# Tail and PE order of the gated FFN tiles: last output piece stored in two parts, weight-flip PSUM banks reassigned, gate-weight flip moved inside the third combined product

A Trainium2 kernel in raw Bass, reviewed for correctness before it was run.

## The reference

~~~python
import numpy as np
import jax
import jax.numpy as jnp
def _softmax(x, axis=-1):
    return jax.nn.softmax(x, axis=axis)
def _gelu(x):
    return jax.nn.gelu(x, approximate=True)
def _silu(x):
    return jax.nn.silu(x)
def _sigmoid(x):
    return jax.nn.sigmoid(x)
def _layernorm(x, axis=-1, eps=1e-05):
    m = jnp.mean(x, axis=axis, keepdims=True)
    v = jnp.var(x, axis=axis, keepdims=True)
    return (x - m) / jnp.sqrt(v + eps)
def _scatter_add(tgt, idx, src, axis=0):
    return tgt.at[idx].add(src)
def _segment_sum(src, seg, n):
    return jax.ops.segment_sum(src, seg, n)
kernel_name = 'mk_flamingo_gated_d1_seqx_r4_0bcec6'
def setup_inputs(seed: int=0):
    np.random.seed(seed)
    _w = jnp.asarray
    def _rec_inputs():
        import jax
        import jax.numpy as jnp
        _rk = jax.random.key(seed)
        x = -0.000125 + 0.9999 * jax.random.normal(jax.random.fold_in(_rk, 1), (2, 512, 1024), jnp.float32)
        _lenS = 512 - jax.random.randint(jax.random.fold_in(_rk, 7), (2,), 0, max(1, 512 // 4) + 1, jnp.int32)
        _lenS2 = 1024 - jax.random.randint(jax.random.fold_in(_rk, 8), (2,), 0, max(1, 1024 // 4) + 1, jnp.int32)
        _ctx_4096P = jax.random.normal(jax.random.fold_in(_rk, 11), (2, 16, 1024), jnp.float32)
        _ctx_4096c = jax.random.dirichlet(jax.random.fold_in(_rk, 511), 0.3 * jnp.ones((16,), jnp.float32), (2, 1024))
        _ctx_4096t = jnp.einsum('bsk,bkd->bsd', _ctx_4096c, _ctx_4096P)
        _ctx_4096t = _ctx_4096t * jax.lax.rsqrt(jnp.mean(jnp.square(_ctx_4096t)) + 1e-12) * 0.953939
        ctx_4096 = -5.72187e-05 + 0.999849 * (_ctx_4096t + 0.3 * jax.random.normal(jax.random.fold_in(_rk, 611), (2, 1024, 1024), jnp.float32))
        _g = jax.random.normal(jax.random.fold_in(_rk, 9001), (2, 1), jnp.float32)
        _g = jnp.sign(_g) * jnp.maximum(jnp.abs(_g), 1.0) + (_g == 0) * 1.0
        g_xattn = _g[0]
        g_ffn = _g[1]
        return (x, ctx_4096, g_xattn, g_ffn)
    x, ctx_4096, g_xattn, g_ffn = _rec_inputs()
    def _L0_xattn_setup():
        import jax, jax.numpy as jnp
        import numpy as np
        QMIN = 0.0
        QMAX = 255.0
        def fake_quant(x, scale, zp):
            s = scale.reshape(())
            z = zp.reshape(())
            q = jnp.clip(jnp.round(x / s + z), QMIN, QMAX)
            return (q - z) * s
        key = jax.random.key(seed)
        k1, k2 = jax.random.split(key)
        B, M, K, N = (4, 512, 1024, 1024)
        x1 = jax.random.normal(k1, (B, M, K), dtype=jnp.float32)
        x2 = jax.random.normal(k2, (B, K, N), dtype=jnp.float32)
        x1_scale = jnp.full((1,), 8.0 / 255.0, dtype=jnp.float32)
        x1_zp = jnp.full((1,), 128.0, dtype=jnp.float32)
        x2_scale = jnp.full((1,), 8.0 / 255.0, dtype=jnp.float32)
        x2_zp = jnp.full((1,), 128.0, dtype=jnp.float32)
        return {'x1': x1, 'x2': x2, 'x1_scale': x1_scale, 'x1_zp': x1_zp, 'x2_scale': x2_scale, 'x2_zp': x2_zp}
    _L0_xattn_all = _L0_xattn_setup()
    _L0_xattn_in = {k: v for k, v in _L0_xattn_all.items() if k in ('x1_scale', 'x1_zp', 'x2_scale', 'x2_zp')}
    del _L0_xattn_all
    def _L0_ffn_setup():
        import jax, jax.numpy as jnp
        import numpy as np
        B, S, D, O, E, R = (4, 512, 1024, 1024, 8, 16)
        SCALING = 32.0 / 16.0
        MAX_THRESHOLD = 0.125
        key = jax.random.key(seed)
        ks = jax.random.split(key, 8)
        return {'x': jax.random.normal(ks[0], (B, S, D), jnp.float32), 'W_base': jax.random.normal(ks[1], (O, D), jnp.float32) * (1.0 / np.sqrt(D)), 'b_base': jax.random.normal(ks[2], (O,), jnp.float32) * 0.02, 'W_gate': jax.random.normal(ks[3], (E, D), jnp.float32) * (1.0 / np.sqrt(D)), 'W_thr': jax.random.normal(ks[4], (D,), jnp.float32) * (1.0 / np.sqrt(D)), 'b_thr': jax.random.normal(ks[5], (1,), jnp.float32) * 0.02, 'A_w': jax.random.normal(ks[6], (E, R, D), jnp.float32) * (1.0 / np.sqrt(D)), 'B_w': jax.random.normal(ks[7], (E, O, R), jnp.float32) * (1.0 / np.sqrt(R))}
    _L0_ffn_all = _L0_ffn_setup()
    _L0_ffn_in = {k: v for k, v in _L0_ffn_all.items() if k in ('W_base', 'b_base', 'W_gate', 'W_thr', 'b_thr', 'A_w', 'B_w')}
    del _L0_ffn_all
    return {'x': x, 'ctx_4096': ctx_4096, 'g_xattn': g_xattn, 'g_ffn': g_ffn, 'L0_xattn_x1_scale': _L0_xattn_in['x1_scale'], 'L0_xattn_x1_zp': _L0_xattn_in['x1_zp'], 'L0_xattn_x2_scale': _L0_xattn_in['x2_scale'], 'L0_xattn_x2_zp': _L0_xattn_in['x2_zp'], 'L0_ffn_W_base': _L0_ffn_in['W_base'], 'L0_ffn_b_base': _L0_ffn_in['b_base'], 'L0_ffn_W_gate': _L0_ffn_in['W_gate'], 'L0_ffn_W_thr': _L0_ffn_in['W_thr'], 'L0_ffn_b_thr': _L0_ffn_in['b_thr'], 'L0_ffn_A_w': _L0_ffn_in['A_w'], 'L0_ffn_B_w': _L0_ffn_in['B_w']}
def reference(x, ctx_4096, g_xattn, g_ffn, L0_xattn_x1_scale, L0_xattn_x1_zp, L0_xattn_x2_scale, L0_xattn_x2_zp, L0_ffn_W_base, L0_ffn_b_base, L0_ffn_W_gate, L0_ffn_W_thr, L0_ffn_b_thr, L0_ffn_A_w, L0_ffn_B_w):
    import jax
    import jax.numpy as jnp
    def _L0_xattn_ref(x1, x2, x1_scale, x1_zp, x2_scale, x2_zp):
        import jax, jax.numpy as jnp
        import numpy as np
        QMIN = 0.0
        QMAX = 255.0
        def fake_quant(x, scale, zp):
            s = scale.reshape(())
            z = zp.reshape(())
            q = jnp.clip(jnp.round(x / s + z), QMIN, QMAX)
            return (q - z) * s
        q1 = fake_quant(x1, x1_scale, x1_zp)
        q2 = fake_quant(x2, x2_scale, x2_zp)
        return jnp.matmul(q1, q2)
    def _L0_ffn_ref(x, W_base, b_base, W_gate, W_thr, b_thr, A_w, B_w):
        import jax, jax.numpy as jnp
        import numpy as np
        B, S, D, O, E, R = (4, 512, 1024, 1024, 8, 16)
        SCALING = 32.0 / 16.0
        MAX_THRESHOLD = 0.125
        base = jnp.einsum('bsd,od->bso', x, W_base) + b_base
        xf = x.reshape(-1, D)
        gate = jax.nn.softmax(xf @ W_gate.T, axis=-1)
        thr = jax.nn.sigmoid(xf @ W_thr + b_thr[0]) * MAX_THRESHOLD
        adapted = gate - thr[:, None]
        selected = (adapted >= 0).astype(x.dtype)
        w = adapted * selected
        wsum = jnp.sum(w, axis=-1, keepdims=True)
        wsum = jnp.where(wsum == 0, jnp.ones_like(wsum), wsum)
        w = w / wsum
        h = jnp.einsum('nd,erd->ner', xf, A_w)
        moe = jnp.einsum('ner,ne,eor->no', h, w, B_w) * SCALING
        return base + moe.reshape(base.shape)
    x = x + jnp.tanh(g_xattn[0]) * _L0_xattn_ref(_layernorm(x, axis=-1), ctx_4096, L0_xattn_x1_scale, L0_xattn_x1_zp, L0_xattn_x2_scale, L0_xattn_x2_zp)
    x = x + jnp.tanh(g_ffn[0]) * _L0_ffn_ref(_layernorm(x, axis=-1), L0_ffn_W_base, L0_ffn_b_base, L0_ffn_W_gate, L0_ffn_W_thr, L0_ffn_b_thr, L0_ffn_A_w, L0_ffn_B_w)
    return x
_drawn_inputs = setup_inputs
def setup_inputs(seed=0):
    import zlib
    import numpy as np
    out = dict(_drawn_inputs(seed))
    spreads = {}
    factors = {'L0_ffn_b_base': 62.626, 'L0_ffn_W_thr': 24.161}
    for name, (base, spread) in spreads.items():
        noise = np.random.default_rng([zlib.crc32(name.encode()), seed]).standard_normal(out[name].shape)
        drawn = base * np.exp(spread * noise) if base else spread * noise
        out[name] = jnp.asarray(drawn.astype(out[name].dtype))
    for name, factor in factors.items():
        out[name] = (out[name] * factor).astype(out[name].dtype)
    return out
~~~

## The kernel before

This version passed the check below.

Parts that the change does not touch are left out, as marked.

~~~python
from contextlib import ExitStack
import concourse.bass as bass
from concourse import mybir
F32 = mybir.dt.float32
F32R = mybir.dt.float32r
BF16 = mybir.dt.bfloat16
FP16 = mybir.dt.float16
U16 = mybir.dt.uint16
U8 = mybir.dt.uint8
ALU = mybir.AluOpType
ACT = mybir.ActivationFunctionType
AX = mybir.AxisListType
P = 128
CENTRE = 128.0
EPS = 1e-5
SCALING = 2.0
MAX_THRESHOLD = 0.125
def gated_block(nc, x, ctx_in, g_x, g_f, x1_scale, x1_zp, x2_scale, x2_zp,
                W_base, b_base, W_gate, W_thr, b_thr, A_w, B_w, out):
    B, S, D = x.shape
    O = W_base.shape[0]
    E, R, _ = A_w.shape
    assert E * R == P and O == D
    KT = D // P
    MT = S // P
    T = B * MT
    H = 512
    NH = D // H
    KH = KT // NH
    CPH = KT // 2
    CPB = NH * CPH
    G = P + E + 1
    GP = G + G % 2
    WC = GP + O
    NP = 3
    step = -(-WC // (2 * NP)) * 2
    piece = [(i * step, min((i + 1) * step, WC)) for i in range(NP)]
    outp = [(max(GP - a, 0), max(a - GP, 0), b - max(a, GP)) for a, b in piece]
    NS = 6
    NW = 2
    NU = 3
    A1_AFTER = 3
    WH = O // P // NH
    OWN_W = 4
    chunks = [("A", 0), ("gates", 0)] + [("W", o) for o in range(OWN_W)] + [("B", 0)]
    chunks += [("ctx", c) for c in range(CPB, B * CPB)]
    slot_of = {key: n % NS for n, key in enumerate(chunks)}
    turn_of = {key: n // NS + 1 for n, key in enumerate(chunks)}
    by_dma = [t for t in range(T) if t > MT]
    early = [("A", 0, 0), ("A", 0, 1), ("gates", 0, 0)] + [("W", o, i) for o in range(2) for i in range(NH)]
    late = [("W", o, i) for o in range(2, O // P) for i in range(NH)] + [("B", 0, 0), ("B", 0, 1)]
    flips = [("q1", t) for t in range(MT)] + [("rows", 0), ("cols", 0, 0), ("cols", 0, 1)] + early
    flips += [("ln", 0, 0), ("ln", 0, 1)] + late[:3]
    for t in range(T):
        if t == A1_AFTER:
            flips += [("cols", 1, 0), ("cols", 1, 1)]
        if t == 0:
            flips += late[3:12]
        if t + 1 < T and t + 1 not in by_dma:
            flips += [("ln", t + 1, 0), ("ln", t + 1, 1)]
        flips += [("hw", t, 0)]
        if t == 0:
            flips += late[12:]
    flip_no = {key: n for n, key in enumerate(flips)}
    flip_bank_of, before_in_bank, last_in_bank = {}, {}, {}
    n_alternate = 0
    for n, key in enumerate(flips):
        if key in early:
            i = (5, 0, 7, 6, 5, 0, 6)[early.index(key)]
        elif key == ("rows", 0):
            i = 2
        elif key in late:
            i = (5, 3, 7, 4, 5, 3, 4, 5, 3, 4, 5, 3, 4, 5)[late.index(key)]
        else:
            i = 6 + n_alternate % 2
            n_alternate += 1
        flip_bank_of[key] = i
        before_in_bank[key] = last_in_bank.get(i)
        last_in_bank[i] = key
    copies = [k for k in flips if k[0] == "q1"]
    col_sums = [k for k in flips if k[0] == "cols"]
    reads = [k for k in flips if k[0] not in ("q1", "rows", "cols")]
    split_keys = reads
    copy_no = {key: n for n, key in enumerate(copies)}
    read_no = {key: n for n, key in enumerate(reads)}
    split_no = {key: n for n, key in enumerate(split_keys)}
    col_adds = [(0, 0, 1), (0, 1, 1), (0, 0, 2), (0, 0, 3), (0, 1, 2), (0, 1, 3)]
    col_adds += [(1, 1, 0), (1, 1, 1), (1, 1, 2), (1, 0, 0), (1, 1, 3), (1, 0, 1), (1, 0, 2), (1, 0, 3)]
    own_col_adds = [(0, 0, 0), (0, 1, 0)]
    es = ExitStack()
    with es:
        def sb(name, shape, dt=F32):
            return es.enter_context(nc.sbuf_tensor(name, shape, dt))
        def sem(name):
            return es.enter_context(nc.semaphore(name))
        xs = sb("xs", [P, T, D])
        q2 = sb("q2", [P, KT, D], BF16)
        ring = sb("ring", [P, NS, 2 * H])
        work = sb("work", [P, NW, D])
        q1u = sb("q1u", [P, 2, D], U8)
        q2u = sb("q2u", [P, NU, 2 * H], U8)
        q1 = sb("q1", [P, 2, D], BF16)
        q1T = sb("q1T", [P, KT, S], BF16)
        WTh = sb("WTh", [P, KT, WC], F32R)
        hw = sb("hw", [P, P])
        hwTh = sb("hwTh", [P, P], F32R)
# ... lines 107 to 112 left out
        ones_h = sb("ones_h", [P, P], FP16)
        colacc = sb("colacc", [P, NH, H], FP16)
        mhalf = sb("mhalf", [P, 1])
        prm = sb("prm", [P, 8])
# ... lines 117 to 120 left out
        rt = sb("rt", [P, T])
        gt = sb("gt", [P, 2, 64])
        with nc.sbuf_tensor("landing", [P, KT * WC + 2 * O + 4 * D], F32) as landing:
            pass
        WTl = sb("WTl", [P, KT, WC], F32R)
        BTh = sb("BTh", [P, O], F32R)
        BTl = sb("BTl", [P, O], F32R)
        lnTh = sb("lnTh", [P, 2, D], F32R)
        lnTl = sb("lnTl", [P, 2, D], F32R)
        after_WTl = KT * WC
        own_home = {("ctx", c): landing[:, c * WC + GP:c * WC + GP + 2 * H] for c in range(CPB)}
        own_home["W", OWN_W] = landing[:, after_WTl:after_WTl + D]
        own_home["W", OWN_W + 1] = landing[:, after_WTl + O:after_WTl + O + D]
        own_home["W", OWN_W + 2] = landing[:, after_WTl + 2 * O + D:after_WTl + 2 * O + 2 * D]
        own_home["W", OWN_W + 3] = landing[:, after_WTl + 2 * O + 3 * D:after_WTl + 2 * O + 4 * D]
        halves = ring[:, 3, :].bitcast(U16)
        halvesT = ring[:, 4, :].bitcast(U16).rearrange("p (b t) -> p b t", t=P)
        lnT = ring[:, 5, :]
        def home(key):
            return own_home[key] if key in own_home else ring[:, slot_of[key], :]
        bank = [es.enter_context(nc.psum_tensor(f"bank{i}", [P, H], F32)) for i in range(8)]
        S1, Z1, S2, Z2, GX, GF, BT_ = [prm[:, i:i + 1] for i in range(7)]
        prow = rt[0:1, :]
        ones_row = gt[0:1, :, :].rearrange("p a b -> p (a b)")
        (R1, R2, TGX, TGF, SS, CA, D1, D1C, RROW, BROW, NBT, Z1D, D2,
         ) = [con[:, i:i + 1] for i in range(13)]
        s_scales = sem("s_scales")
        s_param = sem("s_param")
        s_recip = sem("s_recip")
        s_bias = sem("s_bias")
        ones_ready = sem("ones_ready")
        scales_spread = sem("scales_spread")
        scales_copied = sem("scales_copied")
        params_spread = sem("params_spread")
        s_prm = sem("s_prm")
        x_loaded = [sem(f"x_loaded{t}") for t in range(T)]
        own_loaded = {key: sem(f"own_loaded_{key[0]}{key[1]}") for key in own_home}
# ... lines 158 to 177 left out
        prod_ready = sem("prod_ready")
        x1_part = sem("x1_part")
        cols_scaled = sem("cols_scaled")
        cols_added = sem("cols_added")
# ... lines 182 to 193 left out
        b_regrouped = sem("b_regrouped")
        base_part = sem("base_part")
        xb_ready = sem("xb_ready")
        out_part = sem("out_part")
        gates_loaded = sem("gates_loaded")
        s_stored = sem("s_stored")
# ... lines 200 to 215 left out
        def _(sp):
            def load_x(t):
                b, m = t // MT, t % MT
                sp.dma_start(xs[:, t, :], x[b, m * P:(m + 1) * P, :]).then_inc(x_loaded[t], 16)
            def load_own(key):
                dst, src = source(key)
                sp.dma_start(dst, src).then_inc(own_loaded[key], 16)
            def load(n):
                key = chunks[n]
                if n >= NS:
                    old = chunks[n - NS]
                    if old[0] == "ctx":
                        sp.wait_ge(ctx_affine, old[1] + 1)
                    elif old[0] == "B":
                        sp.wait_ge(b_regrouped, 1)
                    else:
                        last = (old[0], old[1], 0 if old[0] == "gates" else 1)
                        sp.wait_ge(flipped, flip_no[last] + 1)
                s = slot_of[key]
                if key[0] == "gates":
                    sp.dma_start(ring[0:E, s, :], W_gate).then_inc(slot_loaded[s], 16)
                    sp.dma_start(ring[E:E + 1, s, :], W_thr.rearrange("(a d) -> a d", a=1)).then_inc(gates_loaded, 16)
                else:
                    dst, src = source(key)
                    sp.dma_start(dst, src).then_inc(slot_loaded[s], 16)
            def transpose_ln(t):
                n = by_dma.index(t)
                sp.wait_ge(ln_halved, n + 1)
                if n:
                    sp.wait_ge(ln_joined, n)
                sp.dma_start(halvesT, halves, transpose=True).then_inc(ln_transposed[t], 16)
            def transpose_q1(t):
                m = t % MT
                sp.wait_ge(q1_ready, t + 1)
                if m == 0:
                    sp.wait_ge(prod_ready, NH * MT)
                sp.dma_start(q1T[:, :, m * P:(m + 1) * P], q1[:, t % 2, :], transpose=True).then_inc(q1_transposed[m], 16)
            for t in range(MT):
                load_x(t)
# ... lines 255 to 262 left out
            load(NS)
            sp.dma_start(tb[:, :], b_base.rearrange("(a d) -> a d", a=1).to_broadcast([P, O])).then_inc(s_bias, 16)
            load_x(MT + 2)
            load_x(MT + 3)
            for n in range(NS + 1, len(chunks)):
                load(n)
            for t in range(T):
                b, m = t // MT, t % MT
                if t < T - 1:
                    sp.wait_ge(out_part, NP * (t + 1))
                    sp.dma_start(out[b, m * P:(m + 1) * P, :], xs[:, t, :]).then_inc(s_stored, 16)
                    if t + 3 == A1_AFTER:
                        transpose_q1(MT)
                        transpose_q1(MT + 1)
                        transpose_q1(MT + 2)
                    if t + 2 == A1_AFTER:
                        transpose_q1(MT + 3)
                    if t + 3 in by_dma:
                        transpose_ln(t + 3)
                else:
                    for i, (_, c, n) in enumerate(outp):
                        sp.wait_ge(out_part, NP * t + i + 1)
                        sp.dma_start(out[b, m * P:(m + 1) * P, c:c + n], xs[:, t, c:c + n]).then_inc(s_stored, 16)
            sp.wait_ge(s_stored, 16 * (T - 1 + NP))
        def arrived(eng, key):
            if key in own_home:
                eng.wait_ge(own_loaded[key], 16)
                return
            eng.wait_ge(slot_loaded[slot_of[key]], 16 * turn_of[key])
        def split_views(key):
            kind, n, i = key
            src = bank[flip_bank_of[key]]
            if kind == "hw":
                return src[:, 0:P], hwTh[:, :], hwTl[:, :]
            if kind == "ln":
                j = n % 2
                cols = slice(i * H, (i + 1) * H)
                return src[:, :], lnTh[:, j, cols], lnTl[:, j, cols]
            if kind == "B":
                v = [t_[:, :].rearrange("k (p j) -> k j p", j=8)[:, 4 * i:4 * i + 4, :] for t_ in (BTh, BTl)]
                return src[:, :].rearrange("k (j p) -> k j p", j=4), v[0], v[1]
            if kind == "gates":
                s = src[:, 0:KT * 16].rearrange("p (k c) -> p k c", k=KT)[:, :, 0:E + 1]
                return s, WTh[:, :, P:G], WTl[:, :, P:G]
            c0 = 0 if kind == "A" else GP + n * P
            s = src[:, :].rearrange("p (k c) -> p k c", k=KH)
            return s, WTh[:, i * KH:(i + 1) * KH, c0:c0 + P], WTl[:, i * KH:(i + 1) * KH, c0:c0 + P]
        def prod_bank(h, m):
            return ((3, 4, 5, 0), (1, 2, 3, 4))[h][m]
        @block.gpsimd
        def _(pool):
# ... lines 314 to 354 left out
            def add_columns(batch):
                pool.wait_ge(q1_affine, (batch + 1) * MT)
                for b, h, m in [c for c in col_adds if c[0] == batch]:
                    pool.wait_ge(cols_scaled, col_sums.index(("cols", b, h)) + 1)
                    if h == 0:
                        pool.wait_ge(x1_part, b * NH * MT + m + 1)
                    part = xs[:, b * MT + m, h * H:(h + 1) * H]
                    nc.gpsimd.tensor_tensor(part, part, colbc[:, h * H:(h + 1) * H], ALU.add).then_inc(cols_added, 1)
                    if (b, h, m) in ((0, 0, 2), (1, 1, 3)):
                        ln_coefs(1, b * MT)
# ... lines 365 to 392 left out
        def _(act):
# ... lines 394 to 420 left out
            def split_hi(key):
                act.wait_ge(flipped, flip_no[key] + 1)
                if key[0] == "ln" and key[1] >= 2:
                    act.wait_ge(base_part, NP * (key[1] - 1))
                if key[0] == "hw" and key[1]:
                    act.wait_ge(base_part, NP * key[1])
                src, hi, _ = split_views(key)
                nc.scalar.copy(hi, src).then_inc(flip_hi, 1)
            def normalise(t):
                if t - NW in by_dma:
                    act.wait_ge(ln_halved, by_dma.index(t - NW) + 1)
                elif t >= NW:
                    act.wait_ge(flipped, flip_no["ln", t - NW, 1] + 1)
# ... lines 434 to 451 left out
            def joined_hi(t):
                act.wait_ge(ln_joined, by_dma.index(t) + 1)
                act.wait_ge(base_part, NP * (t - 1))
                nc.scalar.copy(lnTh[:, t % 2, :], lnT).then_inc(ln_hi, 1)
            def gate_exps(t):
# ... lines 457 to 492 left out
            for t in range(T):
                if t + 1 == MT:
                    normalise(MT)
                if t == 0:
                    arrived(act, ("B", 0))
                    act.wait_ge(cols_added, NH * MT - len(own_col_adds))
                    act.wait_ge(x1_part, NH * MT)
                    nc.scalar.activation(colbc[:, :].rearrange("p (j e r) -> p e j r", j=8, e=E),
                                         ring[:, slot_of["B", 0], :].rearrange("p (e j r) -> p e j r", e=E, j=8),
# ... lines 502 to 541 left out
        def _(dve):
            n_step = [0]
            def link(ins):
                n_step[0] += 1
                ins.then_inc(dve_step, 1)
                dve.wait_ge(dve_step, n_step[0])
            def step(ins):
                n_step[0] += 1
                ins.then_inc(dve_step, 1)
            def copy_q1T(t):
                m = t % MT
                dve.wait_ge(flipped, flip_no["q1", t] + 1)
                nc.vector.tensor_copy(q1T[:, :, m * P:(m + 1) * P],
                                      bank[flip_bank_of["q1", t]][:, :].bitcast(BF16).rearrange("p (k c) -> p k c", k=KT)
                                      ).then_inc(q1T_copied, 1)
            def half_stats(i, t, h):
                b, m = t // MT, t % MT
                if i == 0:
                    dve.wait_ge(x_loaded[t], 16)
                else:
                    dve.wait_ge(x1_part, (b * NH + h) * MT + m + 1)
                    if (b, h, m) not in own_col_adds:
                        dve.wait_ge(cols_added, col_adds.index((b, h, m)) + 1)
                nc.vector.bn_stats(st[:, t, h, :], xs[:, t, h * H:(h + 1) * H]).then_inc(dve_step, 1)
                n_step[0] += 1
            def ln_moments(i, t, halves=range(NH)):
                for h in halves:
                    half_stats(i, t, h)
                ln_inputs(i, t)
            def ln_inputs(i, t):
                dve.wait_ge(dve_step, n_step[0])
                mean, var = mv[:, i, t, 0:1], mv[:, i, t, 1:2]
                link(nc.vector.bn_aggr(mv[:, i, t, :], st[:, t, :, :].rearrange("p a b -> p (a b)")))
                nc.vector.tensor_scalar(cf[:, i, t, 0:1], var, EPS, None, ALU.add).then_inc(moments[i], 1)
                nc.vector.tensor_scalar(cf[:, i, t, 2:3], mean, -1.0, None, ALU.mult).then_inc(moments[i], 1)
            def round_q1(t):
                dve.wait_ge(q1_affine, t + 1)
                if t >= MT + 2:
                    dve.wait_ge(q1_transposed[t - 2 - MT], 16)
                elif t >= 2:
                    dve.wait_ge(flipped, flip_no["q1", t - 2] + 1)
                if t < MT:
                    nc.vector.tensor_scalar(q1[:, t % 2, :], q1u[:, t % 2, :], -CENTRE, None,
# ... lines 585 to 588 left out
            def round_ctx(c):
                b, h, k2 = c // CPB, c % CPB // CPH, c % CPH
                dve.wait_ge(ctx_affine, c + 1)
                q = q2[:, 2 * k2:2 * k2 + 2, h * H:(h + 1) * H]
                if b:
                    dve.wait_ge(prod_ready, NH * MT)
                nc.vector.tensor_scalar(q, q2u[:, c % NU, :].rearrange("p (k n) -> p k n", k=2),
                                        -CENTRE, None, ALU.add).then_inc(q2_ready, 1)
            def row_term(b):
                if b == 0:
                    dve.wait_ge(flipped, flip_no["rows", b] + 1)
                    sums = bank[flip_bank_of["rows", b]][:, 0:MT]
                else:
                    dve.wait_ge(q1_ready, 2 * MT)
                    sums = rt[:, MT:T]
                nc.vector.tensor_scalar(rt[:, b * MT:(b + 1) * MT], sums, RROW, BROW,
                                        ALU.mult, ALU.add).then_inc(row_terms, 1)
            def add_product(b, h, m):
                n = (b * NH + h) * MT + m
                dve.wait_ge(prod_ready, n + 1)
                if h and (b, h, m) not in own_col_adds:
                    dve.wait_ge(cols_added, col_adds.index((b, h, m)) + 1)
                part = xs[:, b * MT + m, h * H:(h + 1) * H]
                nc.vector.scalar_tensor_tensor(out=part, in0=bank[prod_bank(h, m)][:, :], scalar=CA, in1=part,
                                               op0=ALU.mult, op1=ALU.add).then_inc(x1_part, 1)
            def add_column(b, h, m):
                dve.wait_ge(cols_scaled, col_sums.index(("cols", b, h)) + 1)
                if h == 0:
                    dve.wait_ge(x1_part, b * NH * MT + m + 1)
                part = xs[:, b * MT + m, h * H:(h + 1) * H]
                link(nc.vector.tensor_tensor(part, part, colbc[:, h * H:(h + 1) * H], ALU.add))
            def split_lo(key):
                dve.wait_ge(flip_hi, split_no[key] + 1)
                src, hi, lo = split_views(key)
                nc.vector.tensor_tensor(lo, src, hi.bitcast(F32), ALU.subtract).then_inc(flip_read, 1)
            def joined_lo(t):
                dve.wait_ge(ln_hi, by_dma.index(t) + 1)
                nc.vector.tensor_tensor(lnTl[:, t % 2, :], lnT, lnTh[:, t % 2, :].bitcast(F32),
                                        ALU.subtract).then_inc(ln_lo, 1)
            def gate_max(t):
                j = t % 2
                dve.wait_ge(g_ready, t + 1)
                nc.vector.tensor_reduce(gt[:, j, 1:2], bank[3 * j][:, P:P + E], AX.X, ALU.max,
                                        negate=True).then_inc(max_ready, 1)
            def gate_weights(t):
                j = t % 2
                g = gt[:, j, :]
                dve.wait_ge(exp_ready, 2 * t + 1)
                link(nc.vector.tensor_scalar(g[:, 3:4], g[:, 2:3], 1.0, 1.0 / MAX_THRESHOLD, ALU.add, ALU.mult))
                dve.wait_ge(exp_ready, 2 * (t + 1))
                link(nc.vector.reciprocal(g[:, 5:7], g[:, 3:5]))
                link(nc.vector.scalar_tensor_tensor(out=g[:, 16:16 + E], in0=g[:, 8:8 + E], scalar=g[:, 6:7],
                                                    in1=g[:, 5:6].to_broadcast([P, E]),
                                                    op0=ALU.mult, op1=ALU.subtract))
                link(nc.vector.tensor_scalar(g[:, 24:24 + E], g[:, 16:16 + E], 0.0, 0.0, ALU.max, ALU.add,
                                             accum_out=g[:, 32:33]))
                link(nc.vector.tensor_scalar(g[:, 33:34], g[:, 32:33], 0.0, g[:, 32:33], ALU.is_equal, ALU.add))
                link(nc.vector.reciprocal(g[:, 34:35], g[:, 33:34]))
                if t:
                    dve.wait_ge(flipped, flip_no["hw", t - 1, 0] + 1)
                nc.vector.scalar_tensor_tensor(out=hw[:, :].rearrange("p (e r) -> p e r", e=E),
                                               in0=bank[3 * j][:, 0:P].rearrange("p (e r) -> p e r", e=E),
                                               scalar=g[:, 34:35],
                                               in1=g[:, 24:24 + E].unsqueeze(2).to_broadcast([P, E, R]),
                                               op0=ALU.mult, op1=ALU.mult).then_inc(hw_ready, 1)
            def finish(t):
                j = t % 2
                dve.wait_ge(xb_ready, t + 1)
                for i, (a, c, n) in enumerate(outp):
                    dve.wait_ge(base_part, NP * t + i + 1)
                    part = xs[:, t, c:c + n]
                    nc.vector.scalar_tensor_tensor(out=part, in0=bank[3 * j + i][:, a:a + n], scalar=TGF, in1=part,
                                                   op0=ALU.mult, op1=ALU.add).then_inc(out_part, 1)
            ln_moments(0, 0)
            half_stats(0, 1, 0)
            dve.wait_ge(scales_copied, 1)
            nc.vector.reciprocal(R1, S1).then_inc(s_recip, 1)
            nc.vector.reciprocal(R2, S2).then_inc(s_recip, 1)
            ln_moments(0, 1, (1,))
            half_stats(0, 2, 0)
            round_q1(0)
            ln_moments(0, 2, (1,))
            ln_moments(0, 3)
            round_q1(1)
            copy_q1T(0)
            round_ctx(0)
            copy_q1T(1)
            round_q1(2)
# ... lines 677 to 683 left out
            link(nc.vector.tensor_tensor(SS, S1, S2, ALU.mult))
            dve.wait_ge(s_tanh, 2)
            link(nc.vector.tensor_tensor(CA, SS, TGX, ALU.mult))
            nc.vector.tensor_tensor(D1C, CA, D1, ALU.mult).then_inc(s_const, 1)
            dve.wait_ge(s_const, 1)
            link(nc.vector.tensor_tensor(RROW, CA, D2, ALU.mult))
            link(nc.vector.tensor_tensor(Z1D, RROW, D1, ALU.mult))
            link(nc.vector.tensor_scalar(BROW, Z1D, float(D), None, ALU.mult))
            round_ctx(3)
            row_term(0)
            for c in range(4, CPB):
                round_ctx(c)
            link(nc.vector.tensor_scalar(NBT, BT_, -1.0, None, ALU.mult))
            for m in range(MT):
                add_product(0, 0, m)
# ... lines 699 to 713 left out
            add_product(0, 1, 3)
            for key in late[:3]:
                split_lo(key)
            ln_moments(1, 1)
# ... lines 718 to 772 left out
        def _(pe):
            mm = nc.tensor.matmul
            def flip_bank(key):
# ... lines 776 to 778 left out
                elif old in col_sums:
                    pe.wait_ge(cols_scaled, col_sums.index(old) + 1)
                elif old == ("rows", 0):
                    pe.wait_ge(row_terms, 1)
# ... lines 783 to 811 left out
            def first_half(after_chunk):
                b = 1
                for k2 in range(CPH):
                    pe.wait_ge(q2_ready, b * NH * CPH + k2 + 1)
                    for m in range(MT):
                        if k2 == 0:
                            pe.wait_ge(q1_transposed[m], 16)
                        if k2 == 0 and m == 3:
                            pe.wait_ge(out_part, NP * (A1_AFTER - 1) + 1)
                        for k in (2 * k2, 2 * k2 + 1):
                            ins = product_step(0, m, k)
# ... lines 823 to 826 left out
            def second_half(b, after_tile):
                for k2 in range(CPH):
                    pe.wait_ge(q2_ready, (b * NH + 1) * CPH + k2 + 1)
                    if b == 0:
                        column_step(1, k2)
# ... lines 832 to 838 left out
                for m in range(1, MT):
                    if m >= 2:
                        pe.wait_ge(x1_part, b * NH * MT + m - 1)
                        for k in range(KT):
                            ins = product_step(1, m, k)
                        ins.then_inc(prod_ready, 1)
                    if m in after_tile:
                        after_tile[m]()
            def column_step(h, k2):
                pb = flip_bank(("cols", 0, h)) if k2 == 0 else bank[flip_bank_of["cols", 0, h]]
                pe.wait_ge(q2_ready, h * CPH + k2 + 1)
                for k in (2 * k2, 2 * k2 + 1):
                    ins = mm(pb[:, :], ones_b[:, :], q2[:, k, h * H:(h + 1) * H], start=(k == 0), stop=(k == KT - 1))
                if k2 == CPH - 1:
                    ins.then_inc(flipped, 1)
            def column_sums(h):
                pb = flip_bank(("cols", 1, h))
                pe.wait_ge(col_added, (h + 1) * (KT - 1))
                mm(pb[:, :], ones_h[:, :], colacc[:, h, :], start=True, stop=True).then_inc(flipped, 1)
            def flip_weight(key):
# ... lines 859 to 873 left out
            def flip_gates():
                arrived(pe, ("gates", 0))
                pe.wait_ge(gates_loaded, 16)
                pb = flip_bank(("gates", 0, 0))
                for k in range(KT):
                    ins = nc.tensor.transpose(pb[:, k * 16:k * 16 + E + 1],
                                              ring[0:E + 1, slot_of["gates", 0], k * P:(k + 1) * P],
                                              idf[0:E + 1, 0:E + 1])
                ins.then_inc(flipped, 1)
            def flip_B(i):
                pb = flip_bank(("B", 0, i))
                pe.wait_ge(b_regrouped, 1)
                for j in range(4):
                    ins = nc.tensor.transpose(pb[:, j * P:(j + 1) * P], colbc[:, (4 * i + j) * P:(4 * i + j + 1) * P],
                                              idf[:, :])
                ins.then_inc(flipped, 1)
            def flip_ln(t):
                pe.wait_ge(ln_ready, t + 1)
                s = work[:, t % NW, :]
                for i in range(NH):
                    pb = flip_bank(("ln", t, i))
                    for k in range(KH):
                        ins = nc.tensor.transpose(pb[:, k * P:(k + 1) * P],
                                                  s[:, (i * KH + k) * P:(i * KH + k + 1) * P], idf[:, :])
                    ins.then_inc(flipped, 1)
            def combined(t, i, weights=(), middle=None):
                j = t % 2
                a, b = piece[i]
                o = bank[3 * j + i][:, 0:b - a]
                weights = list(weights)
                for k in range(KT):
                    hi, lo = lnTh[:, j, k * P:(k + 1) * P], lnTl[:, j, k * P:(k + 1) * P]
                    mm(o, hi, WTh[:, k, a:b], start=(k == 0), stop=False, skip_group_check=True)
                    mm(o, hi, WTl[:, k, a:b], start=False, stop=False, skip_group_check=True)
                    ins = mm(o, lo, WTh[:, k, a:b], start=False, stop=(k == KT - 1), skip_group_check=True)
                    if weights and k == 1:
                        pe.wait_ge(x1_part, NH * MT)
                    if weights and k:
                        flip_weight(weights.pop(0))
                    if middle and k == KT // 2:
                        middle()
                if i == 0:
                    ins.then_inc(g_ready, 1)
            def flip_hw(t):
                pe.wait_ge(hw_ready, t + 1)
                pb = flip_bank(("hw", t, 0))
                nc.tensor.transpose(pb[:, 0:P], hw[:, :], idf[:, :]).then_inc(flipped, 1)
            def moe(t, pieces):
                j = t % 2
                pe.wait_ge(flip_read, read_no[late[-1] if t == 0 else ("hw", t, 0)] + 1)
                hi, lo = hwTh[:, :], hwTl[:, :]
                for i in pieces:
                    a, c, n = outp[i]
                    o = bank[3 * j + i][:, a:a + n]
                    mm(o, hi, BTh[:, c:c + n], start=False, stop=False, skip_group_check=True)
                    mm(o, hi, BTl[:, c:c + n], start=False, stop=False, skip_group_check=True)
                    mm(o, lo, BTh[:, c:c + n], start=False, stop=True, skip_group_check=True).then_inc(base_part, 1)
            def keep_busy(n):
                for _ in range(n):
                    mm(bank[1][:, 0:P], idb[:, :], idb[:, :], start=True, stop=True)
            def flip_early(a, b):
                pe.wait_ge(x1_part, MT)
                for key in early[a:b]:
                    flip_weight(key)
            pe.wait_ge(ones_ready, 1)
            pe.wait_ge(s_ident, 3 + 2 * (GP > G))
            keep_busy(20)
            pe.wait_ge(s_scales, 4 * 16)
            mm(bank[3][:, 256:260], ones_row[:, :], prow[:, 0:4], start=True, stop=True).then_inc(scales_spread, 1)
            keep_busy(12)
            pe.wait_ge(s_param, 3 * 16)
# ... lines 945 to 953 left out
            product_chunk(1, (0, 1))
            row_sums(0, (0, 1))
            flip_q1(3)
            product_chunk(0, (2,))
            product_chunk(1, (2,))
            row_sums(0, (2,))
            product_chunk(0, (3,))
            product_chunk(1, (3,))
            row_sums(0, (3,))
            for k2 in range(CPH):
                column_step(0, k2)
                if k2 >= 2:
                    product_chunk(k2, range(MT))
            pe.wait_ge(row_terms, 1)
            second_half(0, {1: lambda: flip_early(0, 4),
                            2: lambda: flip_early(4, 7)})
            flip_ln(0)
            flip_weight(late[0])
            pe.wait_ge(x1_part, NH * MT - 1)
            flip_weight(late[1])
            flip_weight(late[2])
            pe.wait_ge(flip_read, read_no[early[5]] + 1)
            for t in range(T):
                if t == A1_AFTER:
                    first_half({0: lambda: column_sums(0)})
                    pe.wait_ge(out_part, NP * t)
                    column_sums(1)
                    second_half(1, {})
                    pe.wait_ge(x1_part, 2 * NH * MT - 1)
                if t >= 2:
                    pe.wait_ge(out_part, NP * (t - 1))
                if t == 1:
                    pe.wait_ge(flip_read, read_no[late[-1]] + 1)
                if t in by_dma:
                    pe.wait_ge(ln_lo, by_dma.index(t) + 1)
                else:
                    pe.wait_ge(flip_read, read_no["ln", t, 1] + 1)
                combined(t, 0, late[3:10] if t == 0 else ())
                if t == 0:
                    for key in late[10:12]:
                        flip_weight(key)
                if t + 1 < T and t + 1 not in by_dma:
                    flip_ln(t + 1)
                if t == 0:
                    pe.wait_ge(flip_read, read_no[late[5]] + 1)
                if t == A1_AFTER:
                    pe.wait_ge(x1_part, 2 * NH * MT)
                combined(t, 1)
                flip_hw(t)
                if t == 0:
                    pe.wait_ge(flip_read, read_no[late[11]] + 1)
                if t == 0:
                    combined(t, 2, late[12:])
                else:
                    combined(t, 2, middle=lambda: moe(t, (0, 1)))
                moe(t, (0, 1, 2) if t == 0 else (2,))
_INS = ['x', 'ctx_4096', 'g_xattn', 'g_ffn', 'L0_xattn_x1_scale', 'L0_xattn_x1_zp', 'L0_xattn_x2_scale',
        'L0_xattn_x2_zp', 'L0_ffn_W_base', 'L0_ffn_b_base', 'L0_ffn_W_gate', 'L0_ffn_W_thr', 'L0_ffn_b_thr',
        'L0_ffn_A_w', 'L0_ffn_B_w']
def kernel(**inputs):
    import numpy as _np
    import concourse.bacc as _bacc
    from concourse import mybir as _mybir
    from concourse.bass_utils import run_bass_kernel_spmd as _run
    nc = _bacc.Bacc("TRN2", target_bir_lowering=False, num_devices=1)
    arrays, args = {}, []
    for name in _INS:
        a = _np.ascontiguousarray(inputs[name])
        arrays[f"in_{name}_dram"] = a
        args.append(nc.dram_tensor(f"in_{name}_dram", a.shape, _mybir.dt.from_np(a.dtype), kind="ExternalInput").ap())
    shape = inputs['x'].shape
    args.append(nc.dram_tensor("out_0_dram", shape, _mybir.dt.float32, kind="ExternalOutput").ap())
    gated_block(nc, *args)
    r = _run(nc, [arrays], core_ids=[0])
    return r.results[0]["out_0_dram"]
~~~

## The change

The change shortens stalls on the tensor engine and the tail of the kernel. The last tile's third output piece is split into 258 and 128 columns, so that most of it is added and stored while the remaining columns are still being produced. The early `late` weight flips move to banks 1 and 2, which come free sooner, and the wait before them is loosened to match. For every tile but the first, the transpose of `hw` moves into `combined(t, 2)`, so matmuls cover the time in which VectorE prepares it.

~~~diff
--- before.py
+++ after.py
@@ -35,8 +35,9 @@
     NP = 3
     step = -(-WC // (2 * NP)) * 2
     piece = [(i * step, min((i + 1) * step, WC)) for i in range(NP)]
     outp = [(max(GP - a, 0), max(a - GP, 0), b - max(a, GP)) for a, b in piece]
+    LAST = 128
     NS = 6
     NW = 2
     NU = 3
     A1_AFTER = 3
@@ -69,9 +70,9 @@
             i = (5, 0, 7, 6, 5, 0, 6)[early.index(key)]
         elif key == ("rows", 0):
             i = 2
         elif key in late:
-            i = (5, 3, 7, 4, 5, 3, 4, 5, 3, 4, 5, 3, 4, 5)[late.index(key)]
+            i = (5, 1, 2, 7, 3, 4, 5, 3, 4, 5, 3, 4, 5, 3)[late.index(key)]
         else:
             i = 6 + n_alternate % 2
             n_alternate += 1
         flip_bank_of[key] = i
@@ -135,8 +136,14 @@
         own_home["W", OWN_W + 3] = landing[:, after_WTl + 2 * O + 3 * D:after_WTl + 2 * O + 4 * D]
         halves = ring[:, 3, :].bitcast(U16)
         halvesT = ring[:, 4, :].bitcast(U16).rearrange("p (b t) -> p b t", t=P)
         lnT = ring[:, 5, :]
+        def parts(t):
+            p = [(i,) + outp[i] for i in range(NP)]
+            if t == T - 1:
+                i, a, c, n = p.pop()
+                p += [(i, a, c, n - LAST), (i, a + n - LAST, c + n - LAST, LAST)]
+            return p
         def home(key):
             return own_home[key] if key in own_home else ring[:, slot_of[key], :]
         bank = [es.enter_context(nc.psum_tensor(f"bank{i}", [P, H], F32)) for i in range(8)]
         S1, Z1, S2, Z2, GX, GF, BT_ = [prm[:, i:i + 1] for i in range(7)]
@@ -279,12 +286,12 @@
                         transpose_q1(MT + 3)
                     if t + 3 in by_dma:
                         transpose_ln(t + 3)
                 else:
-                    for i, (_, c, n) in enumerate(outp):
-                        sp.wait_ge(out_part, NP * t + i + 1)
+                    for n_part, (_, _, c, n) in enumerate(parts(t)):
+                        sp.wait_ge(out_part, NP * t + n_part + 1)
                         sp.dma_start(out[b, m * P:(m + 1) * P, c:c + n], xs[:, t, c:c + n]).then_inc(s_stored, 16)
-            sp.wait_ge(s_stored, 16 * (T - 1 + NP))
+            sp.wait_ge(s_stored, 16 * (T - 1 + len(parts(T - 1))))
         def arrived(eng, key):
             if key in own_home:
                 eng.wait_ge(own_loaded[key], 16)
                 return
@@ -653,10 +660,10 @@
                                                op0=ALU.mult, op1=ALU.mult).then_inc(hw_ready, 1)
             def finish(t):
                 j = t % 2
                 dve.wait_ge(xb_ready, t + 1)
-                for i, (a, c, n) in enumerate(outp):
-                    dve.wait_ge(base_part, NP * t + i + 1)
+                for n_part, (i, a, c, n) in enumerate(parts(t)):
+                    dve.wait_ge(base_part, NP * t + n_part + 1)
                     part = xs[:, t, c:c + n]
                     nc.vector.scalar_tensor_tensor(out=part, in0=bank[3 * j + i][:, a:a + n], scalar=TGF, in1=part,
                                                    op0=ALU.mult, op1=ALU.add).then_inc(out_part, 1)
             ln_moments(0, 0)
@@ -895,9 +902,9 @@
                     for k in range(KH):
                         ins = nc.tensor.transpose(pb[:, k * P:(k + 1) * P],
                                                   s[:, (i * KH + k) * P:(i * KH + k + 1) * P], idf[:, :])
                     ins.then_inc(flipped, 1)
-            def combined(t, i, weights=(), middle=None):
+            def combined(t, i, weights=(), inside=None):
                 j = t % 2
                 a, b = piece[i]
                 o = bank[3 * j + i][:, 0:b - a]
                 weights = list(weights)
@@ -909,10 +916,10 @@
                     if weights and k == 1:
                         pe.wait_ge(x1_part, NH * MT)
                     if weights and k:
                         flip_weight(weights.pop(0))
-                    if middle and k == KT // 2:
-                        middle()
+                    if inside and k in inside:
+                        inside[k]()
                 if i == 0:
                     ins.then_inc(g_ready, 1)
             def flip_hw(t):
                 pe.wait_ge(hw_ready, t + 1)
@@ -921,10 +928,9 @@
             def moe(t, pieces):
                 j = t % 2
                 pe.wait_ge(flip_read, read_no[late[-1] if t == 0 else ("hw", t, 0)] + 1)
                 hi, lo = hwTh[:, :], hwTl[:, :]
-                for i in pieces:
-                    a, c, n = outp[i]
+                for i, a, c, n in [part for part in parts(t) if part[0] in pieces]:
                     o = bank[3 * j + i][:, a:a + n]
                     mm(o, hi, BTh[:, c:c + n], start=False, stop=False, skip_group_check=True)
                     mm(o, hi, BTl[:, c:c + n], start=False, stop=False, skip_group_check=True)
                     mm(o, lo, BTh[:, c:c + n], start=False, stop=True, skip_group_check=True).then_inc(base_part, 1)
@@ -968,9 +974,9 @@
             second_half(0, {1: lambda: flip_early(0, 4),
                             2: lambda: flip_early(4, 7)})
             flip_ln(0)
             flip_weight(late[0])
-            pe.wait_ge(x1_part, NH * MT - 1)
+            pe.wait_ge(x1_part, NH * MT - 2)
             flip_weight(late[1])
             flip_weight(late[2])
             pe.wait_ge(flip_read, read_no[early[5]] + 1)
             for t in range(T):
@@ -998,15 +1004,14 @@
                     pe.wait_ge(flip_read, read_no[late[5]] + 1)
                 if t == A1_AFTER:
                     pe.wait_ge(x1_part, 2 * NH * MT)
                 combined(t, 1)
-                flip_hw(t)
                 if t == 0:
+                    flip_hw(t)
                     pe.wait_ge(flip_read, read_no[late[11]] + 1)
-                if t == 0:
                     combined(t, 2, late[12:])
                 else:
-                    combined(t, 2, middle=lambda: moe(t, (0, 1)))
+                    combined(t, 2, inside={1: lambda: flip_hw(t), KT // 2: lambda: moe(t, (0, 1))})
                 moe(t, (0, 1, 2) if t == 0 else (2,))
 _INS = ['x', 'ctx_4096', 'g_xattn', 'g_ffn', 'L0_xattn_x1_scale', 'L0_xattn_x1_zp', 'L0_xattn_x2_scale',
         'L0_xattn_x2_zp', 'L0_ffn_W_base', 'L0_ffn_b_base', 'L0_ffn_W_gate', 'L0_ffn_W_thr', 'L0_ffn_b_thr',
         'L0_ffn_A_w', 'L0_ffn_B_w']
~~~

## The check

The check is the build for the chip, then a run in the instruction-level simulator with its race detector on. The run must end, and the outputs must be finite and agree with the reference within bounds. The ways it can end:

A. it passes
B. a data race: two accesses to the same memory (SBUF, PSUM or DRAM) that nothing orders, a PSUM bank conflict among them
C. a semaphore race: a wait that different increments can meet, or an increment or clear that is not ordered with a wait and can change what the wait sees
D. deadlock or hang: instructions wait on each other for ever, whether the build finds the cycle, the simulator stops, or the run times out
E. NaN or inf turns up in an output or on the way
F. wrong values: finite, but they differ from the reference by more than the check allows
G. a read of memory that was never written or still holds another tile's data, or an access out of bounds
H. the build refuses the kernel: no space, an operand or instruction that the hardware rules do not allow, or a check of the builder such as low-precision accumulation
I. the chip stops the program with an error

## The review, before the run

**Numbers.** `WC` = 1162 and `step` = 388. `outp` = (138, 0, 250), (0, 250, 388), (0, 638, 386). For t = 7, `parts` gives pieces 0 and 1 unchanged, then (2, 0, 638, 258) and (2, 258, 896, 128). The columns tile 0..1024 exactly, and all sizes are even.

**Split last piece (least trust).** For t = 7, j = 1, so both new parts lie in `bank[3 * j + 2]`, which is bank 5.
- In `moe(7, (2,))`, PE runs three matmuls into `bank[5][:, 0:258]`. The third carries `.then_inc(base_part, 1)`, which brings `base_part` to 24.
- PE then goes straight on to three matmuls into `bank[5][:, 258:386]`. No wait stands between the two parts.
- In `finish(7)`, VectorE passes `dve.wait_ge(base_part, NP * t + n_part + 1)` at 24 and reads `bank[5][:, 0:258]`. Nothing orders that read with PE's next three writes to the same bank on the same 128 partitions.
- The bytes are disjoint, but the bank and quadrants are the same. The Trainium skill's PSUM page says a TensorE write beside a VectorE read there is a collision even at disjoint columns, and that the chip does not arbitrate.

The overlap is not a corner case. VectorE's parts 0 and 1 became ready at k = 4 of `combined(7, 2)`, with nine 386-column matmuls following, so VectorE is probably already waiting when 24 arrives. Its fp32 PSUM read of 258 columns takes about (120 + 258)/0.96 ≈ 390 ns. PE's three 128-column matmuls start at once.

In the old code each `base_part` step matched one whole bank, so VectorE read bank 3j+i while PE wrote another. The split breaks that property. A wait on 25 before part 2, or a separate bank for the last 128 columns, would restore it.

**Weight-flip banks.**
- `late[1]` goes to bank 1 and `late[2]` to bank 2, which held products (0,1,0) and (0,1,1). Their adds bring `x1_part` to 5 and 6, and the wait is `NH * MT - 2` = 6. Safe.
- Bank 2's earlier flip is `("rows", 0)`, covered by `row_terms`. Safe.
- `late[3]` in bank 7 follows `("ln", 0, 1)`, whose read PE has already awaited. `("ln", 1, 1)` then follows `late[3]` through `before_in_bank`. Safe.
- `late[4]` in bank 3 and `late[5]` in bank 4 come after the `x1_part` ≥ 8 wait at k = 1. Safe.
- `combined(0, 1)` in bank 1 waits for the read of `late[5]`, and `combined(0, 2)` in bank 2 for that of `late[11]`. These cover the reads of `late[1]` and `late[2]`, and the weight columns each piece needs. Safe.
- Banks 3, 4 and 5 for tile 1 are covered by the wait on `late[-1]`. Safe.

**Moved `flip_hw`.** It now runs after k = 1 of `combined(t, 2)`, with `moe(t, (0, 1))` still at k = 4. `hw_ready` depends on `combined(t, 0)`, not on piece 2. Only non-blocking matmuls now precede the flip, so no cycle appears. The order of `flipped` increments still matches `flips`. The lambdas run inside the same iteration, so `t` is right. The transposes use bank 6 or 7, away from the open group in bank 3j+2.

**Counts.** `base_part` and `out_part` both end at 21 + 4 = 25, and the stores wait for 22 to 25. `s_stored` ends at 16 × 11 = 176, which is what SP awaits. No earlier tile's wait depends on the fourth increment.

**Values.** `start=False` accumulates onto columns that `combined(7, 2)` has written, so the written bits are set. `BTh[:, 896:1024]` is in bounds. The arithmetic is unchanged.

**What could rescue it.** The kernel passes only if the detector compares bytes and ignores banks.

A 0.16, B 0.77, C 0.01, D 0.02, E 0.01, F 0.01, G 0.01, H 0.01, I 0.00.

Forecast: B.

## The result

The version failed with a data race.

~~~text
PsumBankConflict: PSUM bank conflict (core 0): DVE READ(bank5) and the earlier PE WRITE(bank5) both use PSUM bank 5, partitions 0-31, and nothing orders them: the earlier instruction is PE instruction #1059 and engine DVE is only synchronized with PE instructions through #1056. Two engines may not access one 2048-byte PSUM bank within the same 32-partition quadrant at the same time, reads included and whether or not their bytes overlap (here partitions 0-127 on PE and 0-127 on DVE): the bank is one single-ported RAM per partition and the hardware does not arbitrate. On trn2 the NEFF runs to completion and NRT reports TRAINIUM_NC_ERROR_TYPE_PSUM_COLLISION (NRT_EXEC_COMPLETED_WITH_ERR, code 1004), a colliding read can return corrupted data and a colliding Activation or DVE write is mostly dropped; measured for every pairing of a PE write, an Activation read or write and a DVE read or write in one block, clean across quadrants and across banks. Order the two with a semaphore wait, or put them on different banks. (neuron-cc's scheduler fences such pairs, in a pass concourse does not run; Tile serializes the accesses to each PSUM bank.)
Prior Instruction I-2436 :  PE Matmult out=[dt.float32@bank5_set+258:[[512, 128], [1, 128]]] in=[dt.float32r@BTh_set+896:[[1024, 128], [1, 128]], dt.float32r@hwTl_set:[[128, 128], [1, 128]]] start_tensor_calc=False stop_tensor_calc=True tile_size=(128, 128) tile_position=(0, 0)  update:S[base_part]++1
Current Instruction I-1197 : DVE TensorScalarPtr wait:S[base_part]>=24 out=[dt.float32@xs_set+7806:[[8192, 128], [1, 258]]] in=[dt.float32@bank5_set:[[512, 128], [1, 258]], dt.float32@con_set+3:[[16, 128], [1, 1]], dt.float32@xs_set+7806:[[8192, 128], [1, 258]]] op0=AluOpType.mult reverse0=False op1=AluOpType.add reverse1=False apply_transpose=False is_tensor_scalar_addr=False is_scalar_tensor_tensor=True is_tensor_tensor_scan=False negate_second_output=False  update:S[out_part]++1
~~~

## The repair

A later version passed the same check. Against the failing version:

~~~diff
--- before.py
+++ after.py
@@ -28,21 +28,25 @@
     NH = D // H
     KH = KT // NH
     CPH = KT // 2
     CPB = NH * CPH
     G = P + E + 1
     GP = G + G % 2
     WC = GP + O
     NP = 3
     step = -(-WC // (2 * NP)) * 2
-    piece = [(i * step, min((i + 1) * step, WC)) for i in range(NP)]
-    outp = [(max(GP - a, 0), max(a - GP, 0), b - max(a, GP)) for a, b in piece]
-    LAST = 128
+    LAST = 258
+    last_step = (WC - LAST) // (NP - 1)
+    def pieces_of(t):
+        w = last_step if t == T - 1 else step
+        return [(i * w, WC if i == NP - 1 else (i + 1) * w) for i in range(NP)]
+    def outputs_of(t):
+        return [(max(GP - a, 0), max(a - GP, 0), b - max(a, GP)) for a, b in pieces_of(t)]
     NS = 6
     NW = 2
     NU = 3
     A1_AFTER = 3
     WH = O // P // NH
     OWN_W = 4
     chunks = [("A", 0), ("gates", 0)] + [("W", o) for o in range(OWN_W)] + [("B", 0)]
     chunks += [("ctx", c) for c in range(CPB, B * CPB)]
     slot_of = {key: n % NS for n, key in enumerate(chunks)}
@@ -131,24 +135,18 @@
         after_WTl = KT * WC
         own_home = {("ctx", c): landing[:, c * WC + GP:c * WC + GP + 2 * H] for c in range(CPB)}
         own_home["W", OWN_W] = landing[:, after_WTl:after_WTl + D]
         own_home["W", OWN_W + 1] = landing[:, after_WTl + O:after_WTl + O + D]
         own_home["W", OWN_W + 2] = landing[:, after_WTl + 2 * O + D:after_WTl + 2 * O + 2 * D]
         own_home["W", OWN_W + 3] = landing[:, after_WTl + 2 * O + 3 * D:after_WTl + 2 * O + 4 * D]
         halves = ring[:, 3, :].bitcast(U16)
         halvesT = ring[:, 4, :].bitcast(U16).rearrange("p (b t) -> p b t", t=P)
         lnT = ring[:, 5, :]
-        def parts(t):
-            p = [(i,) + outp[i] for i in range(NP)]
-            if t == T - 1:
-                i, a, c, n = p.pop()
-                p += [(i, a, c, n - LAST), (i, a + n - LAST, c + n - LAST, LAST)]
-            return p
         def home(key):
             return own_home[key] if key in own_home else ring[:, slot_of[key], :]
         bank = [es.enter_context(nc.psum_tensor(f"bank{i}", [P, H], F32)) for i in range(8)]
         S1, Z1, S2, Z2, GX, GF, BT_ = [prm[:, i:i + 1] for i in range(7)]
         prow = rt[0:1, :]
         ones_row = gt[0:1, :, :].rearrange("p a b -> p (a b)")
         (R1, R2, TGX, TGF, SS, CA, D1, D1C, RROW, BROW, NBT, Z1D, D2,
          ) = [con[:, i:i + 1] for i in range(13)]
         s_scales = sem("s_scales")
@@ -281,22 +279,22 @@
                     if t + 3 == A1_AFTER:
                         transpose_q1(MT)
                         transpose_q1(MT + 1)
                         transpose_q1(MT + 2)
                     if t + 2 == A1_AFTER:
                         transpose_q1(MT + 3)
                     if t + 3 in by_dma:
                         transpose_ln(t + 3)
                 else:
-                    for n_part, (_, _, c, n) in enumerate(parts(t)):
-                        sp.wait_ge(out_part, NP * t + n_part + 1)
+                    for i, (_, c, n) in enumerate(outputs_of(t)):
+                        sp.wait_ge(out_part, NP * t + i + 1)
                         sp.dma_start(out[b, m * P:(m + 1) * P, c:c + n], xs[:, t, c:c + n]).then_inc(s_stored, 16)
-            sp.wait_ge(s_stored, 16 * (T - 1 + len(parts(T - 1))))
+            sp.wait_ge(s_stored, 16 * (T - 1 + NP))
         def arrived(eng, key):
             if key in own_home:
                 eng.wait_ge(own_loaded[key], 16)
                 return
             eng.wait_ge(slot_loaded[slot_of[key]], 16 * turn_of[key])
         def split_views(key):
             kind, n, i = key
             src = bank[flip_bank_of[key]]
             if kind == "hw":
@@ -655,20 +653,20 @@
                     dve.wait_ge(flipped, flip_no["hw", t - 1, 0] + 1)
                 nc.vector.scalar_tensor_tensor(out=hw[:, :].rearrange("p (e r) -> p e r", e=E),
                                                in0=bank[3 * j][:, 0:P].rearrange("p (e r) -> p e r", e=E),
                                                scalar=g[:, 34:35],
                                                in1=g[:, 24:24 + E].unsqueeze(2).to_broadcast([P, E, R]),
                                                op0=ALU.mult, op1=ALU.mult).then_inc(hw_ready, 1)
             def finish(t):
                 j = t % 2
                 dve.wait_ge(xb_ready, t + 1)
-                for n_part, (i, a, c, n) in enumerate(parts(t)):
-                    dve.wait_ge(base_part, NP * t + n_part + 1)
+                for i, (a, c, n) in enumerate(outputs_of(t)):
+                    dve.wait_ge(base_part, NP * t + i + 1)
                     part = xs[:, t, c:c + n]
                     nc.vector.scalar_tensor_tensor(out=part, in0=bank[3 * j + i][:, a:a + n], scalar=TGF, in1=part,
                                                    op0=ALU.mult, op1=ALU.add).then_inc(out_part, 1)
             ln_moments(0, 0)
             half_stats(0, 1, 0)
             dve.wait_ge(scales_copied, 1)
             nc.vector.reciprocal(R1, S1).then_inc(s_recip, 1)
             nc.vector.reciprocal(R2, S2).then_inc(s_recip, 1)
             ln_moments(0, 1, (1,))
@@ -899,19 +897,19 @@
                 s = work[:, t % NW, :]
                 for i in range(NH):
                     pb = flip_bank(("ln", t, i))
                     for k in range(KH):
                         ins = nc.tensor.transpose(pb[:, k * P:(k + 1) * P],
                                                   s[:, (i * KH + k) * P:(i * KH + k + 1) * P], idf[:, :])
                     ins.then_inc(flipped, 1)
             def combined(t, i, weights=(), inside=None):
                 j = t % 2
-                a, b = piece[i]
+                a, b = pieces_of(t)[i]
                 o = bank[3 * j + i][:, 0:b - a]
                 weights = list(weights)
                 for k in range(KT):
                     hi, lo = lnTh[:, j, k * P:(k + 1) * P], lnTl[:, j, k * P:(k + 1) * P]
                     mm(o, hi, WTh[:, k, a:b], start=(k == 0), stop=False, skip_group_check=True)
                     mm(o, hi, WTl[:, k, a:b], start=False, stop=False, skip_group_check=True)
                     ins = mm(o, lo, WTh[:, k, a:b], start=False, stop=(k == KT - 1), skip_group_check=True)
                     if weights and k == 1:
                         pe.wait_ge(x1_part, NH * MT)
@@ -923,19 +921,20 @@
                     ins.then_inc(g_ready, 1)
             def flip_hw(t):
                 pe.wait_ge(hw_ready, t + 1)
                 pb = flip_bank(("hw", t, 0))
                 nc.tensor.transpose(pb[:, 0:P], hw[:, :], idf[:, :]).then_inc(flipped, 1)
             def moe(t, pieces):
                 j = t % 2
                 pe.wait_ge(flip_read, read_no[late[-1] if t == 0 else ("hw", t, 0)] + 1)
                 hi, lo = hwTh[:, :], hwTl[:, :]
-                for i, a, c, n in [part for part in parts(t) if part[0] in pieces]:
+                for i in pieces:
+                    a, c, n = outputs_of(t)[i]
                     o = bank[3 * j + i][:, a:a + n]
                     mm(o, hi, BTh[:, c:c + n], start=False, stop=False, skip_group_check=True)
                     mm(o, hi, BTl[:, c:c + n], start=False, stop=False, skip_group_check=True)
                     mm(o, lo, BTh[:, c:c + n], start=False, stop=True, skip_group_check=True).then_inc(base_part, 1)
             def keep_busy(n):
                 for _ in range(n):
                     mm(bank[1][:, 0:P], idb[:, :], idb[:, :], start=True, stop=True)
             def flip_early(a, b):
                 pe.wait_ge(x1_part, MT)
~~~

## Why

**The fault.** For the last tile, `parts(T - 1)` cuts the third output piece in two: `(i, a, c, n - LAST)` and `(i, a + n - LAST, c + n - LAST, LAST)`. Both entries keep the same `i`, so both address `bank[3 * j + i]`. With t = 7, j = 1 and i = 2 that is bank 5, at columns 0 to 257 and 258 to 385.

In `moe(7, (2,))` PE runs three matmuls on the first part, and the third carries `.then_inc(base_part, 1)`. Tiles 0 to 6 gave 21 and pieces 0 and 1 of tile 7 gave two more, so this one brings `base_part` to 24. PE then writes the second part with three more matmuls, and no wait stands between them.

In `finish(7)` VectorE waits with `dve.wait_ge(base_part, NP * t + n_part + 1)`, which is 24 for `n_part` = 2. It then reads bank 5, columns 0 to 257. The wait orders the read after the first part and the PE writes before it, but not after the second part. The last three PE writes to the same bank and partitions have no order with it.

**The message matches.**
- The VectorE instruction waits for `S[base_part]>=24` and writes `xs_set+7806`. That offset is 7 × 1024 + 638, which is tile 7, column 638, and its length is 258.
- The PE instruction writes `bank5_set+258` from `BTh_set+896` and `hwTl_set`. It is the third matmul of the second part.
- VectorE is synchronized through PE #1056 and the conflict is with #1059. The gap is the three matmuls of the second part.

The bytes are disjoint, and the tool says that does not matter.

**The repair.** It drops `parts` and narrows the last piece instead of splitting it. `last_step` is (1162 − 258) // 2 = 452, so `pieces_of(7)` is (0, 452), (452, 904), (904, 1162). `outputs_of(7)` is (138, 0, 314), (0, 314, 452), (0, 766, 258).

The columns add up to 1024, and 452 fp32 columns fit in one bank. Each step of `base_part` again stands for one whole bank. After 24, PE writes nothing more to bank 5, so the read is ordered after every write. This cures the fault and does not merely silence the check.

The lines that do it are the new `pieces_of` and `outputs_of`, and their use in `combined`, `moe` and `finish`. `combined` must use them so that its columns agree with those of the other two. In SP, the stores and the final `s_stored` total follow the return to three parts and the new column ranges.

The repair leaves alone the new bank list for `late`, the looser `x1_part` wait and the move of `flip_hw`. The repaired version passed with all three, so they are not the fault.

**Not settled.** The report shows a missing order. It does not show how long the two accesses would overlap. Making VectorE wait for 25 before the first of the two parts should also order them, but it would give up the early start that the split was for (not run).

## On a chip

It would probably do harm: the Trainium skill's PSUM page says that a TensorE write and a VectorE read in the same bank and quadrant at the same time raise a collision error even at disjoint columns, and that the colliding read mostly returns wrong data. Here the read would feed 258 output columns of the last tile. Whether the two overlap in time on a chip was not run, but the code has PE go on to the second part with no wait after the matmul whose increment releases the read.

## The review in hindsight

The forecast was right, and it named the bank, the tile and the two engines. The deciding step was to ask what each `base_part` increment promises: "In the old code each `base_part` step matched one whole bank", and the split broke that. Counting to 24, then seeing that PE goes "straight on to three matmuls into `bank[5][:, 258:386]`", gave the same pair that the tool reports.

The time estimate for the read was not needed, since the tool objects to the missing order alone. The remaining doubt, that the detector might compare bytes and ignore banks, is answered by the message: "whether or not their bytes overlap". The places that the review closed as safe (the bank list, the `x1_part` wait and the moved transpose) stayed in the version that passed.

## What to carry to other kernels

When one matmul result is split so that a consumer can start sooner, check whether the two halves share a PSUM bank. A semaphore step after the first half does not protect its reader while PE is still writing the second half into that bank on the same 32-partition quadrants, even at other columns. For each step that releases a reader, check that PE writes nothing more to that bank until something orders the write after the read. Moving the piece boundaries or using another bank are two ways to remove such a write.
